# A change to a kernel

A Trainium2 kernel in raw Bass. Each change is traced through the code before it is run; then its result is given, and at the end why.

## The inputs

From the reference program:

~~~python
kernel_name = 'mk_flamingo_gated_d2_seqx_r8_d9e3c0'
~~~

The reference program's inputs, by name, type and shape:

~~~text
x: float32 [4, 256, 128]
ctx_1024: float32 [4, 256, 128]
g_xattn: float32 [2]
g_ffn: float32 [2]
L0_xattn_W_q: float32 [128, 128]
L0_xattn_W_k: float32 [128, 128]
L0_xattn_W_v: float32 [128, 128]
L0_xattn_b_v: float32 [128]
L0_xattn_W_o: float32 [128, 128]
L0_xattn_b_o: float32 [128]
L0_ffn_A: float32 [6, 100, 16]
L0_ffn_B: float32 [6, 16, 128]
L0_ffn_w_gate: float32 [128, 6]
L0_ffn_wt_w: float32 [128, 128]
L0_ffn_wt_b: float32 [128]
L0_ffn_wd_w: float32 [128, 128]
L0_ffn_wd_b: float32 [128]
L0_ffn_scale: float32 [1]
L1_xattn_Wq: float32 [128, 512]
L1_xattn_Wk: float32 [128, 512]
L1_xattn_Wv: float32 [128, 512]
L1_xattn_Wo: float32 [512, 128]
L1_xattn_bo: float32 [128]
L1_ffn_W1: float32 [8, 128, 512]
L1_ffn_b1: float32 [8, 512]
L1_ffn_W2: float32 [8, 512, 128]
L1_ffn_b2: float32 [8, 128]
L1_ffn_Wr: float32 [128, 8]
L1_ffn_br: float32 [8]
L1_ffn_gamma: float32 [128]
L1_ffn_beta: float32 [128]
~~~

## The kernel

This version passes the check below. Parts that the changes do not touch are left out, as marked.

~~~python
import math
from contextlib import ExitStack
import concourse.bass as bass
from concourse import mybir
B, S, D = 4, 256, 128
P = 128
NT = B * S // P
H0, D0 = 16, 8
NX, NL, NR = 6, 100, 16
NER = NX * NR
D1 = 64
NE, F = 8, 512
FT = F // P
KR = 6 * D0
PLANES = ((slice(0, 3), slice(3, 5), slice(5, 6)), (slice(1, 6, 2), slice(2, 5, 2), slice(0, 1)))
KS = KR + 2
UNITS = ((1, 0), (1, 1), (0, 0), (1, 2), (1, 3), (0, 1))
NU = len(UNITS)
BIG = 1.0e30
EPS_LN = 1e-5
EPS_LOG = 1.1920928955078125e-07
V_G, V_BO0, V_BO1, V_GAM, V_BET, V_BR, V_SC, V_WDB = 0, 4, 132, 260, 388, 516, 524, 525
NVEC = 525
C_ID, C_MASK, C_W6 = 0, 128, 384
NCONST = 390
def table(text):
    return [(t.split(":")[0], *map(int, t.split(":")[1:])) for t in text.split()]
PE_ORDER = table("""
xT:0:0 pk:0 pq:0 xT:0:1 pk:1 pq:1 tok:0 kv:0:0 xT:0:2 kv:0:1 pk:2 pq:2 xT:0:3 pk:3 pq:3 kv:1:0 kv:1:1 S:0 S:1
# ... lines 30 to 41 left out
ACT_ORDER = table("""
xTc:0:0 v0c:0 hi:0 xTc:0:1 hi:1 tokc:0 v0c:1 cst kvc:0:0 xTc:0:2 kvc:0:1 v0c:2 hi:2 xTc:0:3 hi:3 kvc:1:0 v0c:3
kvc:1:1 kvc:2:0 MTc:0 kvc:2:1 e0:0:0 e0:0:1 e0:1:0 e0:1:1 MTc:1 e0:2:0 e0:2:1 ho:0 e0:3:0 e0:3:1 e0:4:0 ho:1
e0:4:1 e0:5:0 e0:5:1 e0:6:0 MTc:2 e0:6:1 oTc:0 e0:7:0 e0:7:1 ho:2 e0:8:0 e0:8:1 e0:9:0 e0:9:1 xTc:1:0 ho:3
e0:10:0 e0:10:1 e0:11:0 mkc:0 MTc:3 oTc:1 tokc:1 e0:11:1 ete:0 ho:4 kvc:3:0 e0:12:0 ptec:0 xTc:1:1 e0:12:1
e0:13:0 ho:5 e0:13:1 mkc:1 exp0:0 oTc:2 ete:1 log0:0 e0:14:0 e0:14:1 ptec:1 kvc:3:1 xTc:1:2 exp0:1 xTc:2:0
e0:15:0 e0:15:1 log0:1 qc:0 mkc:2 ho:6 e1:0 ho:7 e1:1 ete:2 oTc:3 pta:0 xTc:2:1 e1:2 e1:3 qc:1 ptec:2 pta:1
xTc:1:3 e1:4 pta:2 mkc:3 exp0:2 ot:0 pta:3 ete:3 log0:2 ot:1 e1:5 ptec:3 pta:4 xTc:2:2 e1:6 e1:7 exp0:3 qc:2
pta:5 xTc:3:0 log0:3 e1:8 pta:6 ot:2 pta:7 e1:9 xTc:2:3 e1:10 pta:8 qc:3 ot:3 pta:9 e1:11 e1:12 pta:10 ot:4
pta:11 e1:13 ot:5 e1:14 pta:12 e1:15 pta:13 xTc:3:1 pta:14 ot:6 pta:15 xTc:3:2 ot:7 gelu:0 gelu:1 xTc:3:3 gelu:2
gelu:3 gelu:4 gelu:5 gelu:6 gelu:7
""")
DVE_ORDER = table("""
st:0:0 ln:0:0 st:0:1 ln:0:1 st:0:2 st:0:3 sres:0 mid:0 lo:0 ln:0:2 sres:1 mid:1 lo:1 ln:0:3 sres:2 mid:2 lo:2
sres:3 mid:3 lo:3 mx:0 mx:1 mx:2 mx:3 mx:4 mx:5 mparts:0 mx:6 mx:7 mx:8 mx:9 mx:10 mx:11 mparts:1 mx:12 mx:13
mx:14 hn:0 mx:15 mx:16 mx:17 mparts:2 hn:1 mx:18 mx:19 mx:20 mx:21 awo0:0 mx:22 ln:1:0 hn:2 mx:23 gat:0 mparts:3
hn:3 ym:0 smx:0 awo0:1 nrm:0 hn:4 ln:1:1 gat:1 um:0 hn:5 ym:1 smx:1 awo0:2 nrm:1 add0:0 ln:1:2 um:1 ln:2:0 gat:2
add0:1 nm:0 hn:6 ym:2 nm:1 rc:0 smx:2 ln:2:1 hn:7 nm:2 nrm:2 rc:1 ptd:0 nm:3 rc:2 awo0:3 ln:1:3 rc:3 ptd:1 nm:4
um:2 gat:3 rc:4 ptd:2 ym:3 ptd:3 smx:3 nm:5 nrm:3 add0:2 ptd:4 ln:2:2 awo1:0 nm:6 rc:5 um:3 nm:7 rc:6 rc:7
ln:3:0 ptd:5 nm:8 add0:3 ptd:6 nm:9 rl:0 rc:8 ptd:7 ln:2:3 nm:10 rc:9 rc:10 ptd:8 ptd:9 nm:11 nm:12 rc:11 awo1:1
nm:13 rc:12 ptd:10 ridx:0 ptd:11 ln:3:1 rwk:0 nm:14 rc:13 ptd:12 nm:15 rc:14 awo1:2 ptd:13 rc:15 ln:3:2 rl:1
ptd:14 ptd:15 ridx:1 rl:2 awo1:3 base:0 rwk:1 ridx:2 ln:3:3 fin:0 fin:1 rl:3 base:1 ridx:3 fin:2 out:0 rwk:2
fin:3 base:2 fin:4 rwk:3 fin:5 out:1 base:3 fin:6 out:2 fin:7 out:3
""")
POOL_ORDER = table("""
vaset rstd:0:0 rstd:0:1 rstd:0:2 rstd:0:3 mask:0 mask:1 vecp mask:2 mask:3 bias:0:0 mask:4 mask:5 mask:6
rstd:1:0 mask:7 bias:0:1 mask:8 mask:9 mask:10 mask:11 rstd:1:1 mask:12 bias:0:2 mask:13 pexp:0 ws:0 rstd:1:2
rstd:2:0 pexp:1 bias:0:3 ws:1 mask:14 mask:15 rstd:2:1 norm:0 norm:1 rstd:1:3 norm:2 norm:3 norm:4 pexp:2
bias:1:0 ws:2 bias:1:1 rstd:2:2 rstd:3:0 norm:5 norm:6 pexp:3 ws:3 norm:7 rstd:2:3 bias:1:2 norm:8 norm:9
norm:10 r1b:0 norm:11 rstd:3:1 norm:12 r1c:0 bias:1:3 norm:13 norm:14 rstd:3:2 norm:15 r1b:1 r1b:2 r1c:1
rstd:3:3 r1b:3 bias:2:0 bias:2:1 rstd:4:0 r1c:2 rstd:4:1 bias:2:2 bias:2:3 r1c:3 rstd:4:2 rstd:4:3
""")
SP_ORDER = table("""
x:0 x:1 c:0 w0 x:2 c:1 w1:1 w1:2 c:2 so:0:0 so:0:1 so:0:2 so:1:0 so:1:1 so:1:2 si:0 so:2:0 so:2:1 so:2:2 si:1
wo:0 one si:2 shift:0 so:3:0 so:3:1 vec so:3:2 wo:1 w1:0 shift:1 si:3 shift:2 shift:3 w12:0 w12:1 w12:2 w12:3
outd:0 outd:1 outd:2 outd:3
""")
PAIRED = ("pk", "tok", "kv", "S", "T", "yk", "lg", "pte", "U", "val", "q", "sc", "tp", "hid", "eo")
RING = [op for op in PE_ORDER if op[0] in PAIRED]
PAIR = {op: i % 3 for i, op in enumerate(RING)}
FORMER = {op: RING[i - 3] for i, op in enumerate(RING) if i >= 3}
MISC_ORDER = [op for op in PE_ORDER if op[0] in ("xT", "mT", "hT", "oT", "wo0", "gate", "wo1", "r1")]
MISC = {op: i for i, op in enumerate(MISC_ORDER)}
OUT_ORDER = [op for op in PE_ORDER if op[0] in ("AV", "av1") and op[1] % 2 == 0]
KV = {op[1:]: i + 1 for i, op in enumerate([op for op in PE_ORDER if op[0] == "kv"])}
def build_program(nc, x, ctxT, w0, wo0, btg, aa, wtd, vecs, cols, w1, wo1, wr, bias, w12, consts,
                  out, qk_scr):
    fp32, bf16, u32 = mybir.dt.float32, mybir.dt.bfloat16, mybir.dt.uint32
    ALU = mybir.AluOpType
    ACT = mybir.ActivationFunctionType
    AXX = mybir.AxisListType.X
    ctx = ExitStack()
    with ctx:
        def sb(name, shape, dt=fp32):
            return ctx.enter_context(nc.sbuf_tensor(name, shape, dt))
        def sem(name):
            return ctx.enter_context(nc.semaphore(name))
        W0 = sb("W0", [P, 3, P])
        WO0 = sb("WO0", [P, P])
        BTG = sb("BTG", [P, NER + NX])
        AA = sb("AA", [NL, NL + NER + 2])
        WTD = sb("WTD", [P, 2, P])
        VEC = sb("VEC", [P, NVEC])
        COL = sb("COL", [P, 2])
        W1 = sb("W1", [P, 3, F])
        WO1 = sb("WO1", [P, 4, P])
        WR = sb("WR", [P, NE])
        CST = sb("CST", [P, NCONST])
        ident = CST[:, C_ID:C_ID + P]
        IDB = sb("IDB", [P, P], bf16)
        MSKB = sb("MSKB", [P, 2, P], bf16)
        HALF = sb("HALF", [P, 2])
        EXPB = sb("EXPB", [P, NE])
        TG4 = sb("TG4", [P, 4])
        GT = sb("GT", [P, P])
        X = sb("X", [P, NT, D])
        XH = sb("XH", [P, NT, D])
        XT = sb("XT", [P, B * S])
        CT = sb("CT", [P, B * S])
        ST = sb("ST", [P, NT, 6])
        MV = sb("MV", [P, NT, 2])
        VE = sb("VE", [P, NT])
        RS = sb("RS", [P, NT])
        POOLED = sb("POOLED", [P, 16384])
        BIGF = POOLED[:, :]
        QK = BIGF[:, 0:8192].bitcast(bf16).rearrange("p (a b n) -> p a b n", a=2, b=B)
        QKh = QK.rearrange("p a b (h t) -> p a b h t", t=S)
        BLOCK = [BIGF[:, 1024 * i:1024 * (i + 1)] for i in range(16)]
        SPLIT = [BIGF[:, 8192 + 768 * b:8192 + 768 * (b + 1)].bitcast(bf16).rearrange(
            "p (k t) -> p k t", k=6) for b in range(B)]
        ONE = sb("ONE", [2, S], bf16)
        PARTS = sb("PARTS", [P, 2, 12, S], bf16)
        VA = sb("VA", [P, NT, H0, 32])
        PT0 = sb("PT0", [P, 3, 4, 384])
        VAF = VA[:, :, :, :].rearrange("p a b c -> p (a b c)")
        PT0F = PT0[:, :, :, :].rearrange("p a b c -> p (a b c)")
        PARTF = PARTS[:, :, :, :].rearrange("p a b c -> p (a b c)").bitcast(fp32)
        RES = PT0F[:, 2048:3072].rearrange("p (a n) -> p a n", a=2)
        MX0 = sb("MX0", [P, B, 2, 2, H0 // 2])
        MP = sb("MP", [P, B, 2, 2, 2, H0 // 2], bf16)
        MT = sb("MT", [32, 2, S], bf16)
        OTS = PARTF[:, 0:1024].rearrange("p (a n) -> p a n", a=2)
        RC0 = sb("RC0", [P, 2, 8])
        OD = sb("OD", [P, 2, 2, P])
        ODT = sb("ODT", [P, 2, S])
        ZT = sb("ZT", [P, NER + 1])
        BW = sb("BW", [NER + 2, P])
        GM = sb("GM", [P, 2])
        T1 = sb("T1", [P, 2, NX])
        OH = sb("OH", [P, B, 2, NER + 2], bf16)
        MK = sb("MK", [NER + 2, B, S], bf16)
        YM = sb("YM", [NER, 2, S])
        NM0 = sb("NM0", [P, NT])
        TE = sb("TE", [P, NT, NL])
        SM0 = sb("SM0", [P, NT])
        RM0 = sb("RM0", [P, NT])
        PTE = sb("PTE", [NL, B, S])
        UM = sb("UM", [NER + 2, 2, S])
        CE = sb("CE", [P, S])
        ZE = sb("ZE", [P, S])
        LNV = sb("LNV", [P, S])
        WS = sb("WS", [P, S])
        KT1 = sb("KT1", [P, 4, B * S])
        V1 = sb("V1", [P, NT, F])
        QT1 = VAF[:, 2048:4096].rearrange("p (a c s) -> p a c s", a=2, c=4)
        OT1 = PT0F[:, 0:2048].rearrange("p (a c s) -> p a c s", a=2, c=4)
        PR = [BLOCK[k].rearrange("p (h i j) -> p h i j", h=2, i=2) for k in (0, 1, 2)]
        PT1 = [BLOCK[k].rearrange("p (h j i) -> p h j i", h=2, j=2) for k in (4, 5, 6)]
        W12 = [BLOCK[k] for k in (11, 12, 13, 3, 7, 8, 9, 10)]
        HT = BIGF[:, 14336:16384].rearrange("p (a f s) -> p a f s", a=2, f=FT)
# ... lines 172 to 174 left out
        MS = sb("MS", [P, B])
        LG = sb("LG", [P, B, NE])
        LX = sb("LX", [P, B, NE])
        MR = sb("MR", [P, B])
        ER = sb("ER", [P, B, NE])
        SR = sb("SR", [P, B])
        RR = sb("RR", [P, B])
        RW = sb("RW", [P, B, NE])
        TOP = sb("TOP", [P, B, 8])
        IDX = sb("IDX", [P, B, 8], u32)
        DD = sb("DD", [P, B])
        E2 = sb("E2", [P, B])
        DEN = sb("DEN", [P, B])
        WK = sb("WK", [P, B, 2])
        BI = sb("BI", [P, 2 * B, FT + D])
        Y = PARTF[:, 1024:1536].rearrange("p (a n) -> p a n", a=2)
        PS = ctx.enter_context(nc.psum_tensor("PS", [P, 8, 512], fp32))
        PSF = PS[:, :, :].rearrange("p k n -> p (k n)")
        def banks(k, n=512):
            return PSF[:, 512 * k:512 * k + n]
        def pair(*op):
            return banks(2 * PAIR[op], 1024)
        misc = banks(7)
        d_x = [sem(f"d_x_{i}") for i in range(3)]
        d_ctx = [sem(f"d_ctx_{i}") for i in range(3)]
        d_c, d_w0, d_wt, d_vec, d_g, s_yg = map(sem, ("d_c", "d_w0", "d_wt", "d_vec", "d_g", "s_yg"))
        d_w1 = [sem(f"d_w1_{i}") for i in range(3)]
        d_late = [sem(f"d_late_{i}") for i in range(2)]
        d_btg, d_aa, d_wtd, d_i = map(sem, ("d_btg", "d_aa", "d_wtd", "d_i"))
        s_cst, s_tanh = map(sem, ("s_cst", "s_tanh"))
        s_xbo = [sem(f"s_xbo_{i}") for i in range(3)]
        s_mv, s_rstd = [sem(f"s_mv_{i}") for i in range(5)], [sem(f"s_rstd_{i}") for i in range(5)]
        s_xh, s_xt = [sem(f"s_xh_{i}") for i in range(4)], [sem(f"s_xt_{i}") for i in range(4)]
        s_mp7 = sem("s_misc_full")
# ... lines 209 to 218 left out
        s_rc1, s_p1p = sem("s_rc1"), sem("s_p1p")
        s_k1, s_k1c = sem("s_k1"), sem("s_k1c")
        s_sta, s_stb, s_pa, s_p0, s_pm, s_av0, s_ots, s_od, s_odt = map(
            sem, ("s_sta", "s_stb", "s_pa", "s_p0", "s_pm", "s_av0", "s_ots", "s_od", "s_odt"))
        s_oh, s_yk, s_ym, s_mk, s_lg, s_te = map(sem, ("s_oh", "s_yk", "s_ym", "s_mk", "s_lg", "s_te"))
        s_pe, s_nrm, s_pte, s_ptec, s_u, s_um, s_acc = map(
            sem, ("s_pe", "s_nrm", "s_pte", "s_ptec", "s_u", "s_um", "s_acc"))
        s_ce, s_cg, s_ln, s_ws = map(sem, ("s_ce", "s_cg", "s_ln", "s_ws"))
        s_s1, s_nm1, s_e1, s_t1, s_pt1a, s_pt1d, s_av1, s_ot1 = map(
            sem, ("s_s1", "s_nm1", "s_e1", "s_t1", "s_pt1a", "s_pt1d", "s_av1", "s_ot1"))
        s_q1p, s_q1, s_lgr, s_er, s_idx, s_dd, s_e2 = map(
            sem, ("s_q1p", "s_q1", "s_lgr", "s_er", "s_idx", "s_dd", "s_e2"))
        d_bias = [sem(f"d_bias_{b}") for b in range(B)]
        d_w12 = [sem(f"d_w12_{b}") for b in range(B)]
        s_h, s_g, s_y, s_yc, s_fin, d_out = map(sem, ("s_h", "s_g", "s_y", "s_yc", "s_fin", "d_out"))
        c_dve, c_pool = sem("c_dve"), sem("c_pool")
        def chain(eng, s):
            count = [0]
            def link(ins):
                count[0] += 1
                ins.then_inc(s, 1)
                eng.wait_ge(s, count[0])
            return link
        block = ctx.enter_context(nc.Block())
        @block.sync
        def _(sp):
            xr = x.rearrange("(t p) d -> p t d", p=P)
            cut = (0, S, 2 * S, 4 * S)
            def load_x(i):
                t = slice(cut[i] // P, cut[i + 1] // P)
                sp.dma_start(X[:, t, :], xr[:, t, :]).then_inc(d_x[i], 16)
            def load_ctx(i):
                sp.dma_start(CT[:, cut[i]:cut[i + 1]], ctxT[:, cut[i]:cut[i + 1]]).then_inc(d_ctx[i], 16)
            def load_w0():
                sp.dma_start(W0[:, :, :], w0).then_inc(d_w0, 16)
            def load_w1(i):
                sp.dma_start(W1[:, i, :], w1[:, i, :]).then_inc(d_w1[i], 16)
            def ones_rows():
                sp.wait_ge(s_one, 1)
                for r in range(2):
                    sp.dma_start(QK[64 * r + KR:64 * r + KS, 1, :, :].rearrange("p b (h t) -> p (b h) t", t=S),
                                 ONE[:, :].unsqueeze(1).to_broadcast([2, B * H0 // 2, S])).then_inc(d_one, 16)
            def split_out(b, part):
                sp.wait_ge((s_hi, s_mid, s_parts)[part], b + 1)
                for side in range(2):
                    sp.dma_start(qk_scr[b, side, PLANES[side][part]].rearrange("k p t -> p k t"),
                                 SPLIT[b][:, 3 * side + part:3 * side + part + 1].to_broadcast(
                                     [P, 3 - part, S])).then_inc(d_scr[b], 16)
            def split_in(b):
                sp.wait_ge(d_scr[b], 96)
                for r in range(2):
                    src = qk_scr[b].rearrange("a k (d q h) t -> q (k d) a (h t)", q=2, d=D0)
                    sp.dma_start(QK[64 * r:64 * r + KR, :, b, :], src[r]).then_inc(d_qk[b], 16)
            def vectors():
                sp.dma_start(VEC[:, V_BO0:NVEC], vecs[V_BO0:NVEC].partition_broadcast(P)).then_inc(d_vec, 16)
            def load_wo(i):
                if i == 0:
                    sp.dma_start(WO0[:, :], wo0).then_inc(d_late[0], 16)
                if i == 1:
                    sp.dma_start(WO1[:, :, :], wo1).then_inc(d_late[1], 16)
                    sp.dma_start(WR[:, :], wr).then_inc(d_late[1], 16)
            def shift(b):
                sp.wait_ge(s_mt, b + 1)
                sp.dma_start(QK[64 + KR:64 + KS, 0, b, :].rearrange("k (h t) -> k h t", t=S),
                             MT[16:32, b % 2, :]).then_inc(d_shift[b], 16)
            def experts(b):
                if b == 1:
                    sp.wait_ge(s_p0, 4 * B)
                sp.wait_ge(s_idx, b + 1)
                for k in range(2):
                    e = sp.value_load(IDX[0:1, b, k:k + 1], min_val=0, max_val=NE - 1)
                    sp.dma_start(W12[2 * b + k],
                                 w12[bass.ds(e, 1)].rearrange("o p n -> (o p) n")).then_inc(d_w12[b], 16)
                    sp.dma_start(BI[:, 2 * b + k, :],
                                 bias[bass.ds(e, 1)].rearrange("o p n -> (o p) n")).then_inc(d_bias[b], 16)
            def store(b):
                sp.wait_ge(s_fin, b + 1)
                sp.dma_start(out[b * S:(b + 1) * S].rearrange("(t p) d -> p t d", p=P),
                             X[:, 2 * b:2 * b + 2, :]).then_inc(d_out, 16)
            for kind, *i in SP_ORDER:
                {"so": split_out, "si": split_in, "x": load_x, "c": load_ctx, "w0": load_w0, "w1": load_w1, "one": ones_rows, "vec": vectors,
                 "wo": load_wo, "shift": shift, "w12": experts, "outd": store}[kind](*i)
            sp.wait_ge(d_out, 16 * B)
        @block.gpsimd
        def _(pool):
            link = chain(pool, c_pool)
            g_ = nc.gpsimd
            g_.memset(HALF[:, :], -0.5)
            g_.memset(EXPB[:, :], math.e)
            g_.memset(ONE[:, :], 1.0).then_inc(s_one, 1)
            def rstd(layer, b):
                pool.wait_ge(s_mv[layer], b + 1)
                link(g_.tensor_scalar_add(VE[:, 2 * b:2 * b + 2], MV[:, 2 * b:2 * b + 2, 1], EPS_LN))
                g_.tensor_tensor(RS[:, 2 * b:2 * b + 2], VE[:, 2 * b:2 * b + 2], HALF[:, :],
                                 ALU.pow).then_inc(s_rstd[layer], 1)
            def add_bias(i, b):
                pool.wait_ge(s_xh[(0, 2, 3)[i]], b + 1)
                off = (V_BO0, V_BO1, V_BET)[i]
                xs = X[:, 2 * b:2 * b + 2, :]
                g_.tensor_tensor(xs, xs, VEC[:, off:off + D].unsqueeze(1).to_broadcast([P, 2, D]),
                                 ALU.add).then_inc(s_xbo[i], 1)
            def ones_column():
                g_.memset(VA[:, :, :, 8:9], 1.0)
                g_.memset(VA[:, :, :, 9:32], 0.0).then_inc(s_va0, 1)
            def gated_vectors():
                pool.wait_ge(d_vec, 16)
                pool.wait_ge(s_tanh, 1)
                for off, gate in ((V_BO0, 0), (V_BO1, 1), (V_BET, 3)):
                    g_.tensor_tensor(VEC[:, off:off + D], VEC[:, off:off + D],
                                     TG4[:, gate:gate + 1].to_broadcast([P, D]), ALU.mult)
                link(g_.tensor_tensor(GT[:, :], VEC[:, V_GAM:V_GAM + D],
                                      TG4[:, 3:4].to_broadcast([P, D]), ALU.mult))
            def mask0(n):
                pool.wait_ge(s_p0, n + 1)
                pt = PT0[:, n % 3]
                g_.affine_select(out=pt[:, :, 0:128], in_=pt[:, :, 0:128], compare_op=ALU.is_gt, fill=0.0,
                                 base=1, pattern=[[0, 4], [126, 128]], channel_multiplier=-127)
                g_.affine_select(out=pt[:, :, 256:384], in_=pt[:, :, 256:384], compare_op=ALU.is_gt,
                                 fill=0.0, base=0, pattern=[[0, 4], [1, 128]],
                                 channel_multiplier=-1).then_inc(s_pm, 1)
            def normalise1(n):
                pool.wait_ge(s_rc1, n + 1)
                for h in range(2):
                    pr = PR[n % 3][:, h]
                    g_.tensor_tensor(pr, pr, RC1[:, n % 2, 2 * h:2 * h + 2].unsqueeze(2).to_broadcast([P, 2, S]),
                                     ALU.mult).then_inc(s_p1p, 1)
            def guard_zero(b):
                pool.wait_ge(s_ce, b + 1)
                link(g_.tensor_scalar(ZE[:, :], CE[:, :], 0.0, EPS_LOG, ALU.is_equal, ALU.mult))
                g_.tensor_tensor(CE[:, :], CE[:, :], ZE[:, :], ALU.add).then_inc(s_cg, 1)
            def add_log(b):
                if b >= 1:
                    pool.wait_ge(s_mv[2], b)
                pool.wait_ge(s_ln, b + 1)
                g_.tensor_tensor(WS[:, :], XH[:, 2 * b:2 * b + 2, :].rearrange("p t d -> p (t d)"), LNV[:, :],
                                 ALU.add).then_inc(s_ws, 1)
            def router_exp(b):
                pool.wait_ge(s_lgr, b + 1)
                link(g_.tensor_tensor(LX[:, b, :], LG[:, b, :], MR[:, b:b + 1].to_broadcast([P, NE]), ALU.add))
                g_.tensor_tensor(ER[:, b, :], EXPB[:, :], LX[:, b, :], ALU.pow).then_inc(s_er, 1)
            def second_exp(b):
                pool.wait_ge(s_dd, b + 1)
                g_.tensor_tensor(E2[:, b:b + 1], EXPB[:, 0:1], DD[:, b:b + 1], ALU.pow).then_inc(s_e2, 1)
            for kind, *i in POOL_ORDER:
                {"vaset": ones_column, "vecp": gated_vectors, "rstd": rstd, "bias": add_bias, "mask": mask0,
                 "norm": normalise1, "pexp": guard_zero, "ws": add_log, "r1b": router_exp,
                 "r1c": second_exp}[kind](*i)
        @block.scalar
        def _(act):
            a = nc.scalar
            act.dma_start(CST[:, 0:C_MASK], consts[:, 0:C_MASK]).then_inc(d_i, 16)
            act.dma_start(VEC[:, 0:V_BO0], vecs[0:V_BO0].partition_broadcast(P)).then_inc(d_g, 16)
            act.dma_start(CST[:, C_MASK:NCONST], consts[:, C_MASK:NCONST]).then_inc(d_c, 16)
            act.dma_start(COL[:, :], cols).then_inc(d_wt, 16)
            act.dma_start(BW[NER + 1:NER + 2, :], vecs[V_WDB:V_WDB + D].partition_broadcast(1)).then_inc(d_wdb, 16)
            act.dma_start(BTG[:, :], btg).then_inc(d_btg, 16)
            act.dma_start(WTD[:, :, :], wtd).then_inc(d_wtd, 16)
            act.dma_start(AA[:, :], aa).then_inc(d_aa, 16)
            def wait_misc(*use):
                act.wait_ge(s_mp7, MISC[use] + 1)
            def copy_xT(layer, b):
                wait_misc("xT", layer, b)
                kw = {"accum_out": MS[:, b:b + 1]} if layer == 3 else {}
                a.activation(XT[:, b * S:(b + 1) * S], misc[:, 0:S], ACT.Identity, **kw).then_inc(s_xt[layer], 1)
            act.wait_ge(d_g, 16)
            a.activation(TG4[:, :], VEC[:, V_G:V_G + 4], ACT.Tanh).then_inc(s_tanh, 1)
            a.preload_act_table_set("natural_log_exp_and_others")
            def mask_rows():
                act.wait_ge(d_i, 16)
                act.wait_ge(d_c, 16)
                a.activation(IDB[:, :], ident, ACT.Copy)
                a.activation(MSKB[:, :, :], CST[:, C_MASK:C_MASK + 2 * P].rearrange("p (a b) -> p a b", a=2),
                             ACT.Copy).then_inc(s_cst, 1)
            def high_parts(b):
                act.wait_ge(s_qk, b + 1)
                a.activation(SPLIT[b][:, 0:4:3], pair("pk", b)[:, 0:2 * S].rearrange("p (a t) -> p a t", a=2),
                             ACT.Copy).then_inc(s_hi, 1)
            def values0(b):
                act.wait_ge(s_v0p, b + 1)
                a.activation(VA[:, 2 * b:2 * b + 2, :, 0:8],
                             pair("pk", b)[:, 2 * S:3 * S].rearrange("p (t h d) -> p t h d", t=2, h=H0),
                             ACT.Copy).then_inc(s_v0, 1)
            def expert_factors(t):
                src = pair("tok", t)
                if t == 0:
# ... lines 404 to 410 left out
            def kv(b, x):
                act.wait_ge(s_k1, KV[b, x])
                src = pair("kv", b, x)
                if x == 0:
                    a.activation(KT1[:, :, b * S:(b + 1) * S], src.rearrange("p (c t) -> p c t", c=4),
                                 ACT.Copy).then_inc(s_k1c, 1)
                else:
                    a.activation(V1[:, 2 * b:2 * b + 2, :], src.rearrange("p (t n) -> p t n", t=2),
                                 ACT.Copy).then_inc(s_k1c, 1)
            def exps0(n, i):
                if n == 1 and i == 0:
                    act.wait_ge(s_parts, B)
                if n >= 3 and i == 0:
                    act.wait_ge(s_av0, n - 2)
                full, done = ((s_sta, s_pa), (s_stb, s_p0))[i]
                act.wait_ge(full, n + 1)
                a.activation(PT0[:, n % 3, i:4:2, :], pair("T", n, i).rearrange("p (r n) -> p r n", r=2)[:, :, 0:384],
                             ACT.Exp, scale=D0 ** -0.5).then_inc(done, 1)
            def heads_out(pp):
                act.wait_ge(s_av0, 2 * pp + 2)
                if pp >= 2:
                    act.wait_ge(s_mp7, MISC["hT", pp - 2] + 1)
                a.activation(OTS[:, pp % 2, :], banks(6), ACT.Copy).then_inc(s_ots, 1)
            def maxima_rows(b):
                wait_misc("mT", b)
                if b >= 2:
                    act.wait_ge(d_shift[b - 2], 32)
                a.activation(MT[:, b % 2, :], misc[0:32, 0:128].bitcast(bf16), ACT.Copy).then_inc(s_mt, 1)
                act.wait_ge(s_mt, b + 1)
                act.dma_start(QK[KR:KS, 0, b, :].rearrange("k (h t) -> k h t", t=S),
                              MT[0:16, b % 2, :]).then_inc(d_shift[b], 16)
            def heads_columns(b):
                wait_misc("oT", b)
                a.activation(ODT[:, b % 2, :], misc[:, 0:S], ACT.Identity, bias=COL[:, 0:1]).then_inc(s_odt, 1)
            def mask_te(b):
                act.wait_ge(s_yk, b + 1)
                a.activation(MK[:, b, :], pair("yk", b)[0:NER + 2, 512:640].bitcast(bf16), ACT.Copy).then_inc(s_mk, 1)
            def exps_te(b):
                act.wait_ge(s_te, b + 1)
                for t in range(2):
                    last = a.activation(TE[:, 2 * b + t, :], pair("lg", b)[:, t * P:t * P + NL], ACT.Exp,
                                        bias=NM0[:, 2 * b + t:2 * b + t + 1],
                                        accum_out=SM0[:, 2 * b + t:2 * b + t + 1])
                last.then_inc(s_pe, 1)
            def probs_te(b):
                act.wait_ge(s_pte, b + 1)
                a.activation(PTE[:, b, :], pair("pte", b)[0:NL, 0:S], ACT.Copy).then_inc(s_ptec, 1)
            def exp_delta(b):
                act.wait_ge(s_acc, b + 1)
                if b == 0:
                    act.wait_ge(d_vec, 16)
                if b >= 1:
                    act.wait_ge(s_ln, b)
                a.activation(CE[:, :], pair("val", b)[:, 0:S], ACT.Exp,
                             scale=VEC[:, V_SC:V_SC + 1]).then_inc(s_ce, 1)
            def log_sum(b):
                act.wait_ge(s_cg, b + 1)
                if b >= 1:
                    act.wait_ge(s_ws, b)
                a.activation(LNV[:, :], CE[:, :], ACT.Ln).then_inc(s_ln, 1)
            def queries(b):
                if b < 2:
                    act.wait_ge(s_av0, 4 * (3 + b))
                else:
                    act.wait_ge(s_s1, 4 * (b - 1))
                act.wait_ge(s_q1p, b + 1)
                a.activation(QT1[:, b % 2], pair("q", b).rearrange("p (c t) -> p c t", c=4), ACT.Copy,
                             scale=D1 ** -0.5).then_inc(s_q1, 1)
# ... lines 479 to 491 left out
            def probs1(n):
                if n >= 3:
                    act.wait_ge(s_av1, n - 2)
                act.wait_ge(s_t1, n + 1)
                a.activation(PT1[n % 3][:, 1].rearrange("p j i -> p (j i)"), pair("tp", n)[:, 512:1024],
                             ACT.Copy).then_inc(s_pt1a, 1)
            def outs1(p):
                if p == 0:
                    act.wait_ge(s_av0, 4 * B)
                if p >= 4 and p % 2 == 0:
                    act.wait_ge(s_mp7, MISC["wo1", p // 2 - 2] + 1)
                act.wait_ge(s_av1, 2 * p + 2)
                a.activation(OT1[:, (p // 2) % 2, 2 * (p % 2):2 * (p % 2) + 2, :],
                             banks(6).rearrange("p (c t) -> p c t", c=2), ACT.Copy).then_inc(s_ot1, 1)
            def gelu(m):
                act.wait_ge(d_bias[m // 2], 32)
                act.wait_ge(s_h, m + 1)
                if m >= 2:
                    act.wait_ge(s_y, 2 * m - 2)
                for f in range(FT):
                    last = a.activation(HT[:, m % 2, f, :], pair("hid", m)[:, f * S:(f + 1) * S],
                                        ACT.Gelu, bias=BI[:, m, f:f + 1])
                last.then_inc(s_g, 1)
# ... lines 515 to 521 left out
        def _(dve):
            v = nc.vector
            link = chain(dve, c_dve)
            def wait_misc(*use):
                dve.wait_ge(s_mp7, MISC[use] + 1)
            def stats(layer, b, tiles):
                for t in range(2):
                    last = v.bn_stats(ST[:, 2 * b + t, :], tiles[t])
                link(last)
                for t in (2 * b, 2 * b + 1):
                    last = v.bn_aggr(MV[:, t, :], ST[:, t, :])
                last.then_inc(s_mv[layer], 1)
            def x_tiles(b):
                return X[:, 2 * b, :], X[:, 2 * b + 1, :]
            def first_stats(layer, b):
                dve.wait_ge(d_x[min(b, 2)], 16)
                stats(layer, b, x_tiles(b))
            def apply_norm(layer, b):
                dve.wait_ge(s_rstd[layer], b + 1)
                for t in (2 * b, 2 * b + 1):
                    last = v.tensor_scalar(XH[:, t, :], X[:, t, :], MV[:, t, 0:1], RS[:, t:t + 1],
                                           ALU.subtract, ALU.mult)
                last.then_inc(s_xh[layer], 1)
            def rest(b):
                return RES[:, b % 2, :].rearrange("p (a t) -> p a t", a=2)
            def rest_parts(b):
                if b >= 2:
                    dve.wait_ge(s_parts, b - 1)
                dve.wait_ge(s_hi, b + 1)
                ps = pair("pk", b)[:, 0:2 * S].rearrange("p (a t) -> p a t", a=2)
                v.tensor_tensor(rest(b), ps, SPLIT[b][:, 0:4:3], ALU.subtract).then_inc(s_res, 1)
            def mid_parts(b):
                dve.wait_ge(s_res, b + 1)
                v.tensor_copy(SPLIT[b][:, 1:5:3], rest(b)).then_inc(s_mid, 1)
            def low_parts(b):
                dve.wait_ge(s_mid, b + 1)
                v.tensor_tensor(SPLIT[b][:, 2:6:3], rest(b), SPLIT[b][:, 1:5:3], ALU.subtract).then_inc(s_parts, 1)
            def maxima0(n):
                b, u = divmod(n, NU)
                it, k = UNITS[u]
                hw = 4 - 2 * it
                dve.wait_ge(s_s0, n + 1)
                v.tensor_reduce(MX0[:, b, it, :, hw * k:hw * (k + 1)],
                                pair("S", n).rearrange("p (r h j) -> p r h j", r=2, h=hw),
                                AXX, ALU.max, negate=True).then_inc(s_mx0, 1)
            def maxima_parts(b):
                dve.wait_ge(s_mx0, NU * (b + 1))
                mx = MX0[:, b].rearrange("p i r h -> p (i r) h")
                mp = MP[:, b].rearrange("p i r k h -> p (i r) k h")
                link(v.tensor_copy(mp[:, :, 0, :], mx))
                v.tensor_tensor(mp[:, :, 1, :], mx, mp[:, :, 0, :], ALU.subtract).then_inc(s_mparts, 1)
            def heads_norm(pp):
                b, half = divmod(pp, 2)
                wait_misc("hT", pp)
                z = misc.rearrange("p (i h c) -> p i h c", i=2, h=8)
                link(v.reciprocal(RC0[:, :, :], z[:, :, :, 8]))
                v.tensor_tensor(OD[:, b % 2, :, 64 * half:64 * half + 64].rearrange("p i (h d) -> p i h d", h=8),
                                z[:, :, :, 0:8], RC0[:, :, :].unsqueeze(3).to_broadcast([P, 2, 8, 8]),
                                ALU.mult).then_inc(s_od, 1)
            def add_wo0(b):
                wait_misc("wo0", b)
                dve.wait_ge(s_xbo[0], b + 1)
                xs = X[:, 2 * b:2 * b + 2, :].rearrange("p t d -> p (t d)")
                v.scalar_tensor_tensor(xs, misc[:, S:2 * S], TG4[:, 0:1], xs, ALU.mult, ALU.add).then_inc(s_wo0r, 1)
                dve.wait_ge(s_wo0r, b + 1)
                stats(1, b, x_tiles(b))
            def add_wo1(b):
                wait_misc("wo1", b)
                dve.wait_ge(s_xbo[1], b + 1)
                xs = X[:, 2 * b:2 * b + 2, :].rearrange("p t d -> p (t d)")
                v.scalar_tensor_tensor(xs, misc[:, 0:S], TG4[:, 1:2], xs, ALU.mult, ALU.add).then_inc(s_wo1r, 1)
                dve.wait_ge(s_wo1r, b + 1)
                stats(3, b, x_tiles(b))
            def best_expert(b):
# ... lines 596 to 598 left out
                gate = misc[:, 0:2 * NX].rearrange("p (t e) -> p t e", t=2)
                link(v.tensor_reduce(GM[:, :], gate, AXX, ALU.max))
                v.tensor_tensor(T1[:, :, :], gate, GM[:, :].unsqueeze(2).to_broadcast([P, 2, NX]),
                                ALU.is_ge).then_inc(s_gater, 1)
                dve.wait_ge(s_gater, b + 1)
                link(v.tensor_tensor(T1[:, :, :], T1[:, :, :],
                                     CST[:, C_W6:C_W6 + NX].unsqueeze(1).to_broadcast([P, 2, NX]), ALU.mult))
                link(v.tensor_reduce(GM[:, :], T1[:, :, :], AXX, ALU.max))
                for t in range(2):
                    last = v.tensor_tensor(OH[:, b, t, 0:NER].rearrange("p (e r) -> p e r", r=NR),
                                           T1[:, t, :].unsqueeze(2).to_broadcast([P, NX, NR]),
                                           GM[:, t:t + 1].unsqueeze(2).to_broadcast([P, NX, NR]), ALU.is_ge)
                last.then_inc(s_oh, 1)
            def select_factors(b):
                if b >= 2:
                    dve.wait_ge(s_lg, b - 1)
                dve.wait_ge(s_yk, b + 1)
                dve.wait_ge(s_mk, b + 1)
                v.scalar_tensor_tensor(YM[:, b % 2, :], pair("yk", b)[0:NER, 0:S], D ** -0.5,
                                       MK[0:NER, b, :], ALU.mult, ALU.mult).then_inc(s_ym, 1)
            def maxima_te(b):
                dve.wait_ge(s_lg, b + 1)
                v.tensor_reduce(NM0[:, 2 * b:2 * b + 2],
                                pair("lg", b)[:, 0:S].rearrange("p (t l) -> p t l", t=2)[:, :, 0:NL],
                                AXX, ALU.max, negate=True).then_inc(s_te, 1)
            def normalise_te(b):
                dve.wait_ge(s_pe, b + 1)
                link(v.reciprocal(RM0[:, 2 * b:2 * b + 2], SM0[:, 2 * b:2 * b + 2]))
                te = TE[:, 2 * b:2 * b + 2, :]
                v.tensor_tensor(te, te, RM0[:, 2 * b:2 * b + 2].unsqueeze(2).to_broadcast([P, 2, NL]),
                                ALU.mult).then_inc(s_nrm, 1)
            def select_sums(b):
                if b >= 2:
                    dve.wait_ge(s_acc, b - 1)
                dve.wait_ge(s_u, b + 1)
                v.tensor_tensor(UM[:, b % 2, :], pair("U", b)[0:NER + 2, 0:S], MK[:, b, :], ALU.mult).then_inc(s_um, 1)
            def add_te(b):
                dve.wait_ge(s_ws, b + 1)
                xf = X[:, 2 * b:2 * b + 2, :].rearrange("p t d -> p (t d)")
                link(v.scalar_tensor_tensor(xf, WS[:, :], TG4[:, 2:3], xf, ALU.mult, ALU.add))
                stats(2, b, x_tiles(b))
            def maxima1(n):
                k = n % 2
                if n >= 2:
                    dve.wait_ge(s_e1, n - 1)
                dve.wait_ge(s_s1, n + 1)
                v.tensor_reduce(NM1[:, k, :], pair("sc", n).rearrange("p (c j) -> p c j", j=S),
                                AXX, ALU.max, negate=True).then_inc(s_nm1, 1)
            def reciprocal1(n):
                k = n % 2
                if n >= 2:
                    dve.wait_ge(s_p1p, 2 * n - 2)
                dve.wait_ge(s_e1, n + 1)
                v.reciprocal(RC1[:, k, :], SM1[:, k, :]).then_inc(s_rc1, 1)
            def probs1(n):
                if n >= 3:
                    dve.wait_ge(s_av1, n - 2)
                dve.wait_ge(s_t1, n + 1)
                v.tensor_copy(PT1[n % 3][:, 0].rearrange("p j i -> p (j i)"),
                              pair("tp", n)[:, 0:512]).then_inc(s_pt1d, 1)
            def router_logits(b):
                wait_misc("r1", b)
                v.scalar_tensor_tensor(LG[:, b, :], misc[:, 0:NE], 1.0 / S, VEC[:, V_BR:V_BR + NE],
                                       ALU.mult, ALU.add).then_inc(s_r1r, 1)
                dve.wait_ge(s_r1r, b + 1)
                v.tensor_reduce(MR[:, b:b + 1], LG[:, b, :], AXX, ALU.max, negate=True).then_inc(s_lgr, 1)
            def router_top(b):
                dve.wait_ge(s_er, b + 1)
                link(v.tensor_reduce(SR[:, b:b + 1], ER[:, b, :], AXX, ALU.add))
                link(v.reciprocal(RR[:, b:b + 1], SR[:, b:b + 1]))
                link(v.tensor_scalar(RW[:, b, :], ER[:, b, :], RR[:, b:b + 1], None, ALU.mult))
                link(v.max(TOP[:, b, :], RW[:, b, :]))
                v.tensor_tensor(DD[:, b:b + 1], TOP[:, b, 1:2], TOP[:, b, 0:1], ALU.subtract).then_inc(s_dd, 1)
                v.max_index(IDX[:, b, :], TOP[:, b, :], RW[:, b, :]).then_inc(s_idx, 1)
            def router_weights(b):
                dve.wait_ge(s_e2, b + 1)
                link(v.tensor_scalar(DEN[:, b:b + 1], E2[:, b:b + 1], 1.0, None, ALU.add))
                link(v.reciprocal(WK[:, b, 0:1], DEN[:, b:b + 1]))
                link(v.tensor_tensor(WK[:, b, 1:2], E2[:, b:b + 1], WK[:, b, 0:1], ALU.mult))
            def base(b):
                if b >= 2:
                    dve.wait_ge(s_fin, b - 1)
                dve.wait_ge(d_bias[b], 32)
                y2 = Y[:, b % 2, :].rearrange("p (t d) -> p t d", t=2)
                b2 = [BI[:, 2 * b + k, FT:FT + D].unsqueeze(1).to_broadcast([P, 2, D]) for k in range(2)]
                link(v.scalar_tensor_tensor(y2, b2[0], WK[:, b, 0:1], XH[:, 2 * b:2 * b + 2, :],
                                            ALU.mult, ALU.add))
                link(v.scalar_tensor_tensor(y2, b2[1], WK[:, b, 1:2], y2, ALU.mult, ALU.add))
            def finish(m):
                b, k = divmod(m, 2)
                yb = Y[:, b % 2, :]
                if k == 0:
                    dve.wait_ge(s_y, 2 * m + 2)
                    both = pair("eo", m).rearrange("p (t n) -> p t n", t=2)[:, :, 0:D]
                    y2 = yb.rearrange("p (t d) -> p t d", t=2)
                    v.scalar_tensor_tensor(y2, both, WK[:, b, 0:1], y2, ALU.mult, ALU.add).then_inc(s_yc, 1)
                    dve.wait_ge(s_yc, m + 1)
                    return
                for t in range(2):
                    yt = yb[:, t * D:(t + 1) * D]
                    dve.wait_ge(s_y, 2 * m + 1 + t)
                    ins = v.scalar_tensor_tensor(yt, pair("eo", m)[:, 512 * t:512 * t + D], WK[:, b, 1:2], yt,
                                                 ALU.mult, ALU.add)
                    if t == 1:
                        ins.then_inc(s_yc, 1)
                        dve.wait_ge(s_yc, m + 1)
                    else:
                        link(ins)
                    last = v.bn_stats(ST[:, 2 * b + t, :], yt)
                link(last)
                for t in range(2):
                    last = v.bn_aggr(MV[:, 2 * b + t, :], ST[:, 2 * b + t, :])
                last.then_inc(s_mv[4], 1)
                dve.wait_ge(s_mv[4], b + 1)
                for t in range(2):
                    yt = yb[:, t * D:(t + 1) * D]
                    v.scalar_tensor_tensor(yt, yt, MV[:, 2 * b + t, 0:1], GT[:, :], ALU.subtract,
                                           ALU.mult).then_inc(s_yg, 1)
            def output(b):
                yb = Y[:, b % 2, :]
                xs = X[:, 2 * b:2 * b + 2, :]
                dve.wait_ge(s_rstd[4], b + 1)
                dve.wait_ge(s_yg, 2 * b + 2)
                dve.wait_ge(s_xbo[2], b + 1)
                for t in range(2):
                    last = v.scalar_tensor_tensor(xs[:, t, :], yb[:, t * D:(t + 1) * D],
                                                  RS[:, 2 * b + t:2 * b + t + 1], xs[:, t, :], ALU.mult, ALU.add)
                last.then_inc(s_fin, 1)
            v.memset(OH[:, :, :, NER:NER + 2], 1.0)
            for kind, *i in DVE_ORDER:
                {"st": first_stats, "ln": apply_norm, "sres": rest_parts, "mid": mid_parts, "lo": low_parts,
                 "mx": maxima0, "mparts": maxima_parts, "hn": heads_norm, "awo0": add_wo0, "gat": best_expert,
                 "ym": select_factors, "smx": maxima_te, "nrm": normalise_te, "um": select_sums, "add0": add_te, "nm": maxima1, "rc": reciprocal1,
                 "ptd": probs1, "awo1": add_wo1, "rl": router_logits, "ridx": router_top, "rwk": router_weights,
                 "base": base, "fin": finish, "out": output}[kind](*i)
        @block.tensor
        def _(pe):
            mm = nc.tensor.matmul
            def pair_free(kind, *i):
                if kind == "pk":
                    pe.wait_ge(s_res, i[0] + 1)
                    pe.wait_ge(s_v0, i[0] + 1)
                elif kind == "tok":
                    pe.wait_ge((s_ztc, s_bwc)[i[0]], 1)
                elif kind == "kv":
                    pe.wait_ge(s_k1c, KV[i[0], i[1]])
                elif kind == "S":
                    pe.wait_ge(s_mx0, i[0] + 1)
                elif kind == "T":
                    pe.wait_ge((s_pa, s_p0)[i[1]], i[0] + 1)
                elif kind == "yk":
                    pe.wait_ge(s_ym, i[0] + 1)
                elif kind == "lg":
                    pe.wait_ge(s_pe, i[0] + 1)
                elif kind == "pte":
                    pe.wait_ge(s_ptec, i[0] + 1)
                elif kind == "U":
                    pe.wait_ge(s_um, i[0] + 1)
                elif kind == "val":
                    pe.wait_ge(s_ce, i[0] + 1)
                elif kind == "q":
                    pe.wait_ge(s_q1, i[0] + 1)
# ... lines 761 to 769 left out
            def take_pair(*op):
                if op in FORMER:
                    pair_free(*FORMER[op])
                return pair(*op)
            def take_misc(*op):
                if MISC[op] == 0:
                    return
                kind, *i = MISC_ORDER[MISC[op] - 1]
                if kind == "xT":
# ... lines 779 to 782 left out
            def take_out(kind, n):
                at = OUT_ORDER.index((kind, n))
                if at:
                    former, m = OUT_ORDER[at - 1]
                    pe.wait_ge({"AV": s_ots, "av1": s_ot1}[former], m // 2 + 1)
            def transpose_x(layer, b):
                take_misc("xT", layer, b)
                pe.wait_ge(s_xh[layer], b + 1)
                for t in range(2):
                    last = nc.tensor.transpose(misc[:, t * P:(t + 1) * P], XH[:, 2 * b + t, :], ident)
                last.then_inc(s_mp7, 1)
            def project_ctx(b):
                bank = take_pair("pk", b)
                if b == 0:
                    pe.wait_ge(d_w0, 16)
                pe.wait_ge(d_ctx[min(b, 2)], 16)
                mm(bank[:, S:2 * S], W0[:, 1, :], CT[:, b * S:(b + 1) * S], start=True, stop=True)
                for t in range(2):
                    last = mm(bank[:, 2 * S + t * P:2 * S + (t + 1) * P], CT[:, b * S + t * P:b * S + (t + 1) * P],
                              W0[:, 2, :], start=True, stop=True)
                last.then_inc(s_v0p, 1)
            def project_q(b):
                pe.wait_ge(s_xt[0], b + 1)
                mm(pair("pk", b)[:, 0:S], W0[:, 0, :], XT[:, b * S:(b + 1) * S],
                   start=True, stop=True).then_inc(s_qk, 1)
            def expert_factors(t):
# ... lines 809 to 882 left out
            def transpose_maxima(b):
                take_misc("mT", b)
                pe.wait_ge(s_mparts, b + 1)
                out16 = misc[0:32, 0:128].bitcast(bf16)
                for it in range(2):
                    last = nc.tensor.transpose(out16[:, it * P:(it + 1) * P],
                                               MP[:, b, it].rearrange("p r k h -> p (r k h)"), IDB[:, :])
                last.then_inc(s_mp7, 1)
            def transpose_heads(pp):
                take_misc("hT", pp)
                pe.wait_ge(s_ots, pp + 1)
                for it in range(2):
                    for q in range(2):
                        last = nc.tensor.transpose(misc[:, (2 * it + q) * P:(2 * it + q + 1) * P],
                                                   OTS[:, pp % 2, q * S + it * P:q * S + (it + 1) * P], ident)
                last.then_inc(s_mp7, 1)
            def transpose_out(b):
                take_misc("oT", b)
                pe.wait_ge(s_od, 2 * b + 2)
                for it in range(2):
                    last = nc.tensor.transpose(misc[:, it * P:(it + 1) * P], OD[:, b % 2, it, :], ident)
                last.then_inc(s_mp7, 1)
# ... lines 905 to 913 left out
            def gate(b):
                take_misc("gate", b)
                pe.wait_ge(d_btg, 16)
                pe.wait_ge(s_xt[1], b + 1)
                for t in range(2):
                    last = mm(misc[:, t * NX:(t + 1) * NX], XT[:, b * S + t * P:b * S + (t + 1) * P],
                              BTG[:, NER:NER + NX], start=True, stop=True)
                last.then_inc(s_mp7, 1)
            def factors(b):
# ... lines 923 to 928 left out
                for t in range(2):
                    last = nc.tensor.transpose(mask[:, t * P:(t + 1) * P], OH[:, b, t, :], IDB[:, :])
                last.then_inc(s_yk, 1)
            def logits(b):
                bank = take_pair("lg", b)
                pe.wait_ge(d_aa, 16)
                pe.wait_ge(s_ym, b + 1)
                for t in range(2):
                    last = mm(bank[:, t * P:t * P + NL], YM[:, b % 2, t * P:(t + 1) * P], AA[0:NER, 0:NL],
                              start=True, stop=True)
                last.then_inc(s_lg, 1)
            def transpose_te(b):
                bank = take_pair("pte", b)
                pe.wait_ge(s_nrm, b + 1)
                for t in range(2):
                    last = nc.tensor.transpose(bank[0:NL, t * P:(t + 1) * P], TE[:, 2 * b + t, :], ident)
                last.then_inc(s_pte, 1)
            def sums(b):
                bank = take_pair("U", b)
                pe.wait_ge(s_ptec, b + 1)
                mm(bank[0:NER + 2, 0:S], AA[:, NL:NL + NER + 2], PTE[:, b, :], start=True, stop=True).then_inc(s_u, 1)
# ... lines 950 to 961 left out
            def queries(b):
                bank = take_pair("q", b)
                pe.wait_ge(d_w1[0], 16)
                pe.wait_ge(s_xt[2], b + 1)
                for c in range(4):
                    last = mm(bank[:, c * S:(c + 1) * S], W1[:, 0, c * P:(c + 1) * P], XT[:, b * S:(b + 1) * S],
                              start=True, stop=True)
                last.then_inc(s_q1p, 1)
# ... lines 970 to 1016 left out
            def router(b):
                take_misc("r1", b)
                pe.wait_ge(s_xt[3], b + 1)
                pe.wait_ge(d_late[1], 32)
                mm(misc[:, 0:NE], MS[:, b:b + 1].to_broadcast([P, P]), WR[:, :], start=True,
                   stop=True).then_inc(s_mp7, 1)
# ... lines 1023 to 1048 left out
def kernel(**inputs):
# ... lines 1050 to 1069 left out
    arrays = {
        "x": i["x"].reshape(B * S, D),
        "ctxT": i["ctx_1024"].reshape(B * S, D).T,
        "w0": np.stack([by_feature(i["L0_xattn_W_q"]), by_feature(i["L0_xattn_W_k"]), i["L0_xattn_W_v"]], 1),
        "wo0": i["L0_xattn_W_o"],
        "btg": cat([i["L0_ffn_B"].reshape(NER, D).T, i["L0_ffn_w_gate"]], 1),
# ... lines 1076 to 1080 left out
        "cols": np.stack([i["L0_xattn_b_v"], i["L0_ffn_wt_b"]], 1),
        "w1": np.stack([i["L1_xattn_Wq"], i["L1_xattn_Wk"], i["L1_xattn_Wv"]], 1),
        "wo1": i["L1_xattn_Wo"].reshape(4, P, D).transpose(1, 0, 2),
        "wr": i["L1_ffn_Wr"],
# ... lines 1085 to 1092 left out
    for name, a in arrays.items():
        a = np.ascontiguousarray(a)
        feed["in_" + name] = a
        args.append(nc.dram_tensor("in_" + name, a.shape, mybir.dt.from_np(a.dtype), kind="ExternalInput").ap())
    args.append(nc.dram_tensor("out_x", (B * S, D), mybir.dt.float32, kind="ExternalOutput").ap())
    args.append(nc.dram_tensor("qk_scr", (B, 2, 6, P, S), mybir.dt.bfloat16, kind="Internal").ap())
    build_program(nc, *args)
    r = run_bass_kernel_spmd(nc, [feed], core_ids=[0])
    return r.results[0]["out_x"].reshape(B, S, D)
~~~

## The check

Each version is built for the chip and then run in the instruction-level simulator with its race detector on. The run must end, and the outputs must be finite and agree with the reference within bounds. A version can fail by a data race, a semaphore race, a deadlock, NaN or inf, wrong values, a read of memory that it has not written, or a refusal by the build. The simulator fills memory that was never written with NaN and refuses most reads of bytes that still belong to an earlier tile. The race detector takes semaphore waits and drains, with what follows from them, as order. Queue order serves between TensorE's matmuls and transposes, except in the row-tile case below; on another engine it does not order a compute instruction's write after an earlier compute instruction's read, whatever the distance. It also counts as data races, when nothing orders them, two engines on one PSUM bank and 32-partition quadrant, reads included; two matmuls from different row tiles of one tiling mode into one bank and quadrant; and two Pool instructions in which different Q7 cores both read or both write the same 16 partitions, the cores being counted from each operand's start partition. A wait on an engine's compute instruction covers its earlier compute instructions. Most reads of SBUF or PSUM bytes last written under another tensor's name are refused, padding included.

## Change 1, to the kernel above

~~~diff
--- before.py
+++ after.py
@@ -72,7 +72,7 @@
 rstd:3:3 r1b:3 bias:2:0 bias:2:1 rstd:4:0 r1c:2 rstd:4:1 bias:2:2 bias:2:3 r1c:3 rstd:4:2 rstd:4:3
 """)
 SP_ORDER = table("""
-x:0 x:1 c:0 w0 x:2 c:1 w1:1 w1:2 c:2 so:0:0 so:0:1 so:0:2 so:1:0 so:1:1 so:1:2 si:0 so:2:0 so:2:1 so:2:2 si:1
+x:0 x:1 c:0 x:2 c:1 w1:1 w1:2 c:2 so:0:0 so:0:1 so:0:2 so:1:0 so:1:1 so:1:2 si:0 so:2:0 so:2:1 so:2:2 si:1
 wo:0 one si:2 shift:0 so:3:0 so:3:1 vec so:3:2 wo:1 w1:0 shift:1 si:3 shift:2 shift:3 w12:0 w12:1 w12:2 w12:3
 outd:0 outd:1 outd:2 outd:3
 """)
@@ -249,8 +249,6 @@
                 sp.dma_start(X[:, t, :], xr[:, t, :]).then_inc(d_x[i], 16)
             def load_ctx(i):
                 sp.dma_start(CT[:, cut[i]:cut[i + 1]], ctxT[:, cut[i]:cut[i + 1]]).then_inc(d_ctx[i], 16)
-            def load_w0():
-                sp.dma_start(W0[:, :, :], w0).then_inc(d_w0, 16)
             def load_w1(i):
                 sp.dma_start(W1[:, i, :], w1[:, i, :]).then_inc(d_w1[i], 16)
             def ones_rows():
@@ -292,13 +290,13 @@
                     sp.dma_start(BI[:, 2 * b + k, :],
                                  bias[bass.ds(e, 1)].rearrange("o p n -> (o p) n")).then_inc(d_bias[b], 16)
             def store(b):
-                sp.wait_ge(s_fin, b + 1)
-                sp.dma_start(out[b * S:(b + 1) * S].rearrange("(t p) d -> p t d", p=P),
-                             X[:, 2 * b:2 * b + 2, :]).then_inc(d_out, 16)
+                for t in (2 * b, 2 * b + 1):
+                    sp.wait_ge(s_fin, t + 1)
+                    sp.dma_start(out[t * P:(t + 1) * P], X[:, t, :]).then_inc(d_out, 16)
             for kind, *i in SP_ORDER:
-                {"so": split_out, "si": split_in, "x": load_x, "c": load_ctx, "w0": load_w0, "w1": load_w1, "one": ones_rows, "vec": vectors,
+                {"so": split_out, "si": split_in, "x": load_x, "c": load_ctx, "w1": load_w1, "one": ones_rows, "vec": vectors,
                  "wo": load_wo, "shift": shift, "w12": experts, "outd": store}[kind](*i)
-            sp.wait_ge(d_out, 16 * B)
+            sp.wait_ge(d_out, 16 * NT)
         @block.gpsimd
         def _(pool):
             link = chain(pool, c_pool)
@@ -307,6 +305,12 @@
             g_.memset(EXPB[:, :], math.e)
             g_.memset(ONE[:, :], 1.0).then_inc(s_one, 1)
             def rstd(layer, b):
+                if layer == 4:
+                    for t in (2 * b, 2 * b + 1):
+                        pool.wait_ge(s_mv[4], t + 1)
+                        link(g_.tensor_scalar_add(VE[:, t:t + 1], MV[:, t:t + 1, 1], EPS_LN))
+                        g_.tensor_tensor(RS[:, t:t + 1], VE[:, t:t + 1], HALF[:, 0:1], ALU.pow).then_inc(s_rstd[4], 1)
+                    return
                 pool.wait_ge(s_mv[layer], b + 1)
                 link(g_.tensor_scalar_add(VE[:, 2 * b:2 * b + 2], MV[:, 2 * b:2 * b + 2, 1], EPS_LN))
                 g_.tensor_tensor(RS[:, 2 * b:2 * b + 2], VE[:, 2 * b:2 * b + 2], HALF[:, :],
@@ -367,6 +371,7 @@
         def _(act):
             a = nc.scalar
             act.dma_start(CST[:, 0:C_MASK], consts[:, 0:C_MASK]).then_inc(d_i, 16)
+            act.dma_start(W0[:, :, :], w0).then_inc(d_w0, 16)
             act.dma_start(VEC[:, 0:V_BO0], vecs[0:V_BO0].partition_broadcast(P)).then_inc(d_g, 16)
             act.dma_start(CST[:, C_MASK:NCONST], consts[:, C_MASK:NCONST]).then_inc(d_c, 16)
             act.dma_start(COL[:, :], cols).then_inc(d_wt, 16)
@@ -677,7 +682,7 @@
                 link(v.tensor_tensor(WK[:, b, 1:2], E2[:, b:b + 1], WK[:, b, 0:1], ALU.mult))
             def base(b):
                 if b >= 2:
-                    dve.wait_ge(s_fin, b - 1)
+                    dve.wait_ge(s_fin, 2 * b - 2)
                 dve.wait_ge(d_bias[b], 32)
                 y2 = Y[:, b % 2, :].rearrange("p (t d) -> p t d", t=2)
                 b2 = [BI[:, 2 * b + k, FT:FT + D].unsqueeze(1).to_broadcast([P, 2, D]) for k in range(2)]
@@ -704,27 +709,23 @@
                         dve.wait_ge(s_yc, m + 1)
                     else:
                         link(ins)
-                    last = v.bn_stats(ST[:, 2 * b + t, :], yt)
-                link(last)
-                for t in range(2):
-                    last = v.bn_aggr(MV[:, 2 * b + t, :], ST[:, 2 * b + t, :])
-                last.then_inc(s_mv[4], 1)
-                dve.wait_ge(s_mv[4], b + 1)
+                    link(v.bn_stats(ST[:, 2 * b + t, :], yt))
+                    v.bn_aggr(MV[:, 2 * b + t, :], ST[:, 2 * b + t, :]).then_inc(s_mv[4], 1)
                 for t in range(2):
                     yt = yb[:, t * D:(t + 1) * D]
+                    dve.wait_ge(s_mv[4], 2 * b + t + 1)
                     v.scalar_tensor_tensor(yt, yt, MV[:, 2 * b + t, 0:1], GT[:, :], ALU.subtract,
                                            ALU.mult).then_inc(s_yg, 1)
             def output(b):
                 yb = Y[:, b % 2, :]
                 xs = X[:, 2 * b:2 * b + 2, :]
-                dve.wait_ge(s_rstd[4], b + 1)
-                dve.wait_ge(s_yg, 2 * b + 2)
                 dve.wait_ge(s_xbo[2], b + 1)
                 for t in range(2):
-                    last = v.scalar_tensor_tensor(xs[:, t, :], yb[:, t * D:(t + 1) * D],
-                                                  RS[:, 2 * b + t:2 * b + t + 1], xs[:, t, :], ALU.mult, ALU.add)
-                last.then_inc(s_fin, 1)
-            v.memset(OH[:, :, :, NER:NER + 2], 1.0)
+                    dve.wait_ge(s_rstd[4], 2 * b + t + 1)
+                    dve.wait_ge(s_yg, 2 * b + t + 1)
+                    v.scalar_tensor_tensor(xs[:, t, :], yb[:, t * D:(t + 1) * D],
+                                           RS[:, 2 * b + t:2 * b + t + 1], xs[:, t, :], ALU.mult,
+                                           ALU.add).then_inc(s_fin, 1)
             for kind, *i in DVE_ORDER:
                 {"st": first_stats, "ln": apply_norm, "sres": rest_parts, "mid": mid_parts, "lo": low_parts,
                  "mx": maxima0, "mparts": maxima_parts, "hn": heads_norm, "awo0": add_wo0, "gat": best_expert,
~~~

### Trace

1. The hunks, in order.
 - SP_ORDER loses `w0`. `load_w0` and its dispatch entry go.
 - `store(b)` becomes two DMAs, one per 128-row tile, on `s_fin` and `d_out`. The final wait becomes `16 * NT`.
 - Pool `rstd` gains a layer 4 branch per tile, touching VE, MV, RS, HALF, `s_mv[4]`, `s_rstd[4]` and `c_pool`.
 - ACT issues the W0 DMA, second in its list, on `d_w0`.
 - `base` waits `s_fin >= 2 * b - 2`.
 - `finish` links each `bn_stats`, increments `s_mv[4]` per tile and waits per tile before the gated product (ST, MV, Y, `s_yg`).
 - `output` waits and increments per tile (`s_rstd[4]`, `s_yg`, `s_fin`).
 - `v.memset(OH[:, :, :, NER:NER + 2], 1.0)`, formerly ahead of the DVE loop, is among the removed lines.

2. W0 load. Does a reader lose its order? The DMA still does `.then_inc(d_w0, 16)`, and `project_ctx(0)` has `pe.wait_ge(d_w0, 16)` before the first printed matmul on W0. PE_ORDER places `pk:0` before `pq:0`, so `project_q` follows that wait on the PE queue. There is one increment of 16 on a dedicated semaphore. The DMA queues before ACT's first wait, `act.wait_ge(d_g, 16)`, so nothing blocks its issue. ACT may start plain DMAs. Closed.

3. Store. For b=0 the tiles are t=0,1 with waits `s_fin >= 1` and `>= 2`; for b=1, 3 and 4; for b=3, 7 and 8. `output` runs in the order b=0,1,2,3 and adds 2 per call, so the count names the right tile if increments arrive in order; the adds are all DVE instructions, whose queue is strict FIFO. `out[t * P:(t + 1) * P]` is [128,128] and `X[:, t, :]` is [128,128]. The row mapping `(t p)` equals the old one. Eight DMAs add 128 and NT is 8, so `16 * NT` = 128 matches. Several DMAs share `d_out`, but only the full total is awaited. Closed.

4. Pool `rstd` on layer 4. For b=0: t=0 waits `s_mv[4] >= 1`, t=1 waits 2. For b=3: 7 and 8. `finish` with k=1 increments twice per batch, so eight in all. `MV[:, t:t + 1, 1]` is [P,1], as is `VE[:, t:t + 1]`; `HALF[:, 0:1]` is [P,1] in SBUF and was written by the Pool memset, with many linked Pool instructions in between. The add is linked before the `pow` reads VE. Could the VE write overtake the layer 3 `pow` reading the same column? In POOL_ORDER `r1c:2` and earlier linked operations follow the layer 3 items for b=0, and `r1b:3` (linked) sits after `rstd:3:3`, before `rstd:4:0`. A link wait on a later Pool instruction covers the earlier ones. The RS write follows DVE's `ln:3` reads, because `s_mv[4]` comes from a later DVE instruction. Closed.

5. `finish`, k=1, m=1, b=0. For t=0: wait `s_y >= 3`, linked update of yt, linked `bn_stats`, then `bn_aggr` raising `s_mv[4]` to 1. For t=1: `s_y >= 4`, update, wait `s_yc >= 2`, linked `bn_stats`, `bn_aggr` to 2. The second loop waits 1 then 2 before reading `MV[:, t, 0:1]`. For m=7, b=3 the waits are 7 and 8. The in-place write of yt follows the linked `bn_stats` that read it. Each step writes its own ST and MV column. Does the MV write for t=0 pass an `ln:3` read of it? Linked instructions after `ln:3:0` on DVE, those of `finish` included, cover it. Closed.

6. `output` and `base`. Output for b=0: `s_rstd[4] >= 1`, `s_yg >= 1`, then `>= 2` for t=1. `s_yg` gains 2 per odd m, and DVE_ORDER has `fin:5` before `out:1`, which only raises it; both Y slots stay separate. The bias add to X is still guarded by `s_xbo[2] >= b + 1`. `base:2` waits `s_fin >= 2`, both tiles of batch 0, and `out:0` precedes it in DVE_ORDER. `base:3` waits 4, and `out:1` precedes it. No cycle: Pool's layer 4 `rstd` itself needs only `s_mv[4]` from DVE, and DVE supplies it before its wait on `s_rstd[4]`. Closed.

7. The OH memset. OH is `sb("OH", [P, B, 2, NER + 2], bf16)` with NER = 96, so columns 96 and 97 exist for each b and t. Who writes them now? `best_expert` writes `OH[:, b, t, 0:NER]`, columns 0 to 95 only. Three lines of `best_expert` before its gate view are left out, and other bodies are partly left out; the diff adds no OH write anywhere, and the printed code holds no other writer of 96:98.

8. Who reads them? `factors` does `nc.tensor.transpose(mask[:, t * P:(t + 1) * P], OH[:, b, t, :], IDB[:, :])`, all 98 columns. For b=0, t=0 it takes columns 96 and 97, never written, where formerly they held 1.0. `mask_te` then copies rows `[0:NER + 2]` into MK[:, 0, :], and `select_sums` multiplies U rows 0 to 97 by MK. Those two rows look like the carriers of constant and bias terms beside `BW[NER + 1:NER + 2, :]`. The same happens for b=1 to 3. OH has its own name and is not a view of another tensor, so no earlier data stands there. The simulator fills it with NaN, and the first reader is this PE transpose.

9. Could something fail before it? The end-of-kernel changes come later and closed in steps 3 to 6; the W0 move closed in step 2. No printed wait depended on the memset, since it carried no semaphore. The missing write therefore meets its first reader on every schedule, at `yk:0`. The form is first a read of unwritten memory; NaN downstream in MK, UM and the output would be its consequence.

10. Forecast: the per-tile tail and the moved W0 load hold, while the deleted initialisation of OH columns 96:98 makes `factors(0)` read bytes that nothing writes. The check is expected to fail by an uninitialised read, with NaN as the alternative label.

Verdict before the run: it reads memory that it has not written, or goes out of bounds (chance of passing: 3 in 100).

### Result

The version produced NaN or inf.

~~~text
NonfiniteError: PS has 512 nan elements, 2.0408163265306123%
~~~

## Trying a fix

Steps 7 and 8 found this fault. The mask view holds `NER + 2` = 98 rows by `S` = 256 columns, 25088 elements; 512 NaN is two rows, 2.04%. OH columns 96:98 need their 1.0 again before `factors`.

~~~diff
--- before.py
+++ after.py
@@ -727,4 +727,5 @@
                                            RS[:, 2 * b + t:2 * b + t + 1], xs[:, t, :], ALU.mult,
                                            ALU.add).then_inc(s_fin, 1)
+            v.memset(OH[:, :, :, NER:NER + 2], 1.0)
             for kind, *i in DVE_ORDER:
                 {"st": first_stats, "ln": apply_norm, "sres": rest_parts, "mid": mid_parts, "lo": low_parts,
~~~

The memset fills columns 96 and 97 for every b and t before any `best_expert`, and the wait on `s_oh`, raised by a later DVE instruction, also covers it for the transposes. No semaphore count or space total changes. The remaining risk is a second fault in the per-tile tail that the early NaN hid; the counts there of 8 for `s_mv[4]`, `s_rstd[4]` and `s_fin` agree, and `base` waits for both tiles, so that risk is small. Chance of passing: 94 in 100.

The patched version passed the check.

The pass confirms that the missing 1.0 in OH was the whole failure in the simulator; the patched version was not run on a chip. The patch cures the fault by filling the two columns again, adds no wait, and gives up neither the per-tile tail nor the moved W0 load; the two were run together, and neither was run alone. That the transposes wait on `s_oh` is a guess at left-out lines of `factors`.

## Why change 1 failed

By the check, memory never written holds NaN, and a PE transpose carries it into PSUM. Before the change the memset ahead of the DVE loop protected these columns, since a wait on a later DVE instruction covers it.

A chip would be harmed too: the code leaves whatever SBUF held in those columns, and `select_sums` multiplies two rows of U by it instead of by 1.0. That is not run.

The trace in hindsight. The cause was right; the predicted form was not. Steps 7 and 8 decided it, by comparing `0:NER` with the 98-column transpose.

Step 9 is false in "The form is first a read of unwritten memory": the message is a `NonfiniteError` on PS. Step 10 repeats this, though it names NaN as the alternative.

Step 4 is false in "`r1c:2` and earlier linked operations": `second_exp` has no link, and `r1c:2` stands after `rstd:4:0`. The linked `r1b:3`, which stands after every layer 3 `rstd` and before `rstd:4:0`, is enough for that argument.

Step 7 rested partly on unprinted lines of `best_expert`; the NaN count, two whole rows, supports that nothing there wrote the columns. The pass of the patched version settles the doubts about the moved W0 load and the per-tile tail for the simulator only.

To carry over. When a change removes an initialising memset, compare the columns that the remaining writers fill with the full width that each reader takes. An unwritten strip carried through a PE transpose may be reported as NaN in PSUM, not as an unwritten read in SBUF.
